# A change to a kernel

A Trainium2 kernel in raw Bass. Each change is traced through the code before it is run; then its result is given, and at the end why.

## The inputs

From the reference program:

~~~python
kernel_name = 'mk_conv_seq_d1_conv_nchw256_r4_849ad8'
_drawn_inputs = setup_inputs
def setup_inputs(seed: int=0):
    np.random.seed(seed)
    _w = jnp.asarray
    def _rec_inputs():
        import jax
        import jax.numpy as jnp
        _gk = jax.random.key(seed)
        x = -0.0003957 + 1 * jax.random.normal(jax.random.fold_in(_gk, 1), (16, 64, 56, 56), jnp.float32)
        return x
    x = _rec_inputs()
    def _L0_conv_setup():
        import jax, jax.numpy as jnp
        import numpy as np
        EPS = 1e-05
        CG_GROUPS = 4
        CG_ALPHA = 2.0
        def conv3x3(x, w, stride=1):
            return jax.lax.conv_general_dilated(x, w, window_strides=(stride, stride), padding=((1, 1), (1, 1)), dimension_numbers=('NCHW', 'OIHW', 'NCHW'))
        def qconv_cg(x, w, theta):
            cin = x.shape[1]
            base = cin // CG_GROUPS
            yp = conv3x3(x[:, :base], w[:, :base])
            yr = conv3x3(x[:, base:], w[:, base:])
            d = jax.nn.sigmoid(CG_ALPHA * (yp - theta[None, :, None, None]))
            return yp + d * yr
        def bn(x, gamma, beta, mean, var):
            inv = gamma * jax.lax.rsqrt(var + EPS)
            return x * inv[None, :, None, None] + (beta - mean * inv)[None, :, None, None]
        key = jax.random.key(seed)
        k0, k1, k2 = jax.random.split(key, 3)
        C = 64
        x = jax.random.normal(k0, (16, C, 56, 56), jnp.float32)
        scale = 1.0 / np.sqrt(C * 9)
        w_a = jax.random.normal(k1, (C, C, 3, 3), jnp.float32) * scale
        w_b = jax.random.normal(k2, (C, C, 3, 3), jnp.float32) * scale
        z = jnp.zeros((C,), jnp.float32)
        o = jnp.ones((C,), jnp.float32)
        return dict(x=x, w_a=w_a, theta_a=z, gamma_a=o, beta_a=z, mean_a=z, var_a=o, w_b=w_b, theta_b=z, gamma_b=o, beta_b=z, mean_b=z, var_b=o)
    _L0_conv_all = _L0_conv_setup()
    _L0_conv_in = {k: v for k, v in _L0_conv_all.items() if k in ('w_a', 'theta_a', 'gamma_a', 'beta_a', 'mean_a', 'var_a', 'w_b', 'theta_b', 'gamma_b', 'beta_b', 'mean_b', 'var_b')}
    del _L0_conv_all
    return {'x': x, 'L0_conv_w_a': _L0_conv_in['w_a'], 'L0_conv_theta_a': _L0_conv_in['theta_a'], 'L0_conv_gamma_a': _L0_conv_in['gamma_a'], 'L0_conv_beta_a': _L0_conv_in['beta_a'], 'L0_conv_mean_a': _L0_conv_in['mean_a'], 'L0_conv_var_a': _L0_conv_in['var_a'], 'L0_conv_w_b': _L0_conv_in['w_b'], 'L0_conv_theta_b': _L0_conv_in['theta_b'], 'L0_conv_gamma_b': _L0_conv_in['gamma_b'], 'L0_conv_beta_b': _L0_conv_in['beta_b'], 'L0_conv_mean_b': _L0_conv_in['mean_b'], 'L0_conv_var_b': _L0_conv_in['var_b']}
def setup_inputs(seed=0):
    import zlib
    import numpy as np
    out = dict(_drawn_inputs(seed))
    spreads = {'L0_conv_theta_a': (0.0, 0.428),
     'L0_conv_gamma_a': (1.0, 0.2),
     'L0_conv_beta_a': (0.0, 0.1),
     'L0_conv_mean_a': (0.0, 0.1),
     'L0_conv_var_a': (1.0, 0.2),
     'L0_conv_theta_b': (0.0, 0.352),
     'L0_conv_gamma_b': (1.0, 0.2),
     'L0_conv_beta_b': (0.0, 0.1),
     'L0_conv_mean_b': (0.0, 0.1),
     'L0_conv_var_b': (1.0, 0.2)}
    factors = {}
    for name, (base, spread) in spreads.items():
        noise = np.random.default_rng([zlib.crc32(name.encode()), seed]).standard_normal(out[name].shape)
        drawn = base * np.exp(spread * noise) if base else spread * noise
        out[name] = jnp.asarray(drawn.astype(out[name].dtype))
    for name, factor in factors.items():
        out[name] = (out[name] * factor).astype(out[name].dtype)
    return out
~~~

## The kernel

This version passes the check below.

~~~python
from contextlib import ExitStack
import concourse.bass as bass
from concourse import mybir
ALU = mybir.AluOpType
ACT = mybir.ActivationFunctionType
F32 = mybir.dt.float32
F32R = mybir.dt.float32r
P = 128
EPS = 1e-5
ALPHA = 2.0
GROUPS = 4
TAPS = 3
BANK = 512
GR = 16
ROWS = 2 * GR
BLK, BLK_B = 8, 9
SHORT, SHORT_PAIRS = 7, 2
YR_BANKS, YP_BANKS = 5, 3
TURNS = ((0, 1, 2, 3), (0, 3, 2, 1), (1, 0, 3, 2), (2, 1, 0, 3))
ROUND = len(TURNS)
OFFSET = (2, 0, 6, 12)
EARLY = 3
WARM = 7
W_BANK, W_STEPS = 4, (40, 50)
XH_IMGS, X_IMGS, H_IMGS, MIX, Z_RING, OUT_RING = 4, 5, 4, 4, 4, 4
MARGIN = 8
SOON = 4
def gated_conv_pair_kernel(nc, x, w_a, theta_a, gamma_a, beta_a, mean_a, var_a,
                           w_b, theta_b, gamma_b, beta_b, mean_b, var_b, out):
    B, C, H, W = x.shape
    assert C == GROUPS * GR and GROUPS * ROWS == P and B % 2 == 0
    SLOTS = H // 2
    XS = SLOTS + 1
    PITCH = W + 1
    HALF = BLK // 2
    HRING = H_IMGS * SLOTS
    EDGE = BLK
    assert BLK_B * PITCH - 1 <= BANK and SLOTS == 3 * BLK + HALF == 3 * BLK_B + 1 and B % EDGE == 0
    a_slots = []
    for pair in range(B // 2):
        size = SHORT if pair < SHORT_PAIRS else BLK
        for img in (2 * pair, 2 * pair + 1):
            a_slots += [[(img, t, size)] for t in range(0, SLOTS - size + 1, size)]
        if SLOTS % size:
            assert SLOTS % size == HALF
            a_slots.append([(2 * pair, SLOTS - HALF, HALF), (2 * pair + 1, SLOTS - HALF, HALF)])
    NA = len(a_slots)
    a_of = {(img, t): n for n, parts in enumerate(a_slots) for img, first, k in parts
            for t in range(first, first + k)}
    NB, NE = 3 * B, B // EDGE
    second = []
    for img in range(B):
        second += [("b", 3 * img + r) for r in range(3)]
        if img == EDGE:
            second.append(("e", 0))
    second[-4:] = [second[-3], second[-2], second[-4], second[-1], ("e", 1)]
    def b_slots(n):
        return n // 3, 1 + n % 3 * BLK_B, BLK_B
    def a_needed(blk):
        kind, n = blk
        if kind == "e":
            return a_of[(n + 1) * EDGE - 1, SLOTS - 1] + 1
        img, s0, k = b_slots(n)
        return max(a_of[img, t] for t in range(s0 - 1, s0 + k)) + 1
    order, place = [], {}
    for n in range(NA + len(second)):
        na = sum(kind == "a" for kind, m in order)
        nb = len(order) - na
        ready = nb < len(second) and na >= a_needed(second[nb]) and place["a", a_needed(second[nb]) - 1] + MARGIN <= n
        blk = second[nb] if na == NA or ready and order[-1][0] == "a" else ("a", na)
        place[blk] = n
        order.append(blk)
    TOTAL = len(order)
    assert TOTAL % ROUND == 0
    AHEAD = sum(kind == "a" for kind, n in order[:2 * ROUND])
    def turn(g, b):
        return TURNS[g].index(b % ROUND)
    def visited(g, visit):
        return visit // ROUND * ROUND + TURNS[g][visit % ROUND]
    def visits(g, b):
        return b // ROUND * ROUND + turn(g, b) + 1
    def bank_groups(b):
        return sorted(range(1, GROUPS), key=lambda g: turn(g, b) * 18 + OFFSET[g])
    def group_before(g, b):
        if g == 0 or g == bank_groups(b)[0]:
            return None
        return bank_groups(b)[bank_groups(b).index(g) - 1]
    def slots_of(blk):
        kind, n = blk
        return BLK_B if kind == "b" else EDGE if kind == "e" else sum(k for img, t, k in a_slots[n])
    def leading(blk):
        return 1 - slots_of(blk) % 2
    second_of = {blk: n for n, blk in enumerate(second)}
    def residual_done(img):
        return second_of["b", 3 * img + 2] + 1
    IN_BANK = (TOTAL - 3, TOTAL - 2)
    BY_TWO = len(second) - 2
    edge_sources = [n for n, parts in enumerate(a_slots) if parts[0][1] == 0 or parts[0][1] + parts[0][2] == SLOTS]
    chunks = []
    for parts in a_slots:
        img, t, k = parts[0]
        last = XS if t + k + HALF >= SLOTS else t + k + 1
        chunks.append((img, t + 1 if t else 0, last) if len(parts) == 1 else None)
    def chunks_needed(n):
        return sum(c is not None for c in chunks[:n + 1])
    with ExitStack() as ctx:
        def sb(name, shape, dt=F32):
            return ctx.enter_context(nc.sbuf_tensor(name, shape, dt))
        def sem(name):
            return ctx.enter_context(nc.semaphore(name))
        x32 = sb("x32", [P, X_IMGS * XS, W])
        x_hi = sb("x_hi", [P, XH_IMGS, 1 + XS * PITCH + 1], F32R)
        x_lo = sb("x_lo", [P, XH_IMGS, 1 + XS * PITCH + 1], F32R)
        h_hi = sb("h_hi", [P, 1 + HRING * PITCH + 1], F32R)
        h_lo = sb("h_lo", [P, 1 + HRING * PITCH + 1], F32R)
        mix = sb("mix", [P, MIX, BLK_B * W])
        z = sb("z", [P, Z_RING, BLK * W])
        rows_out = sb("rows_out", [P, OUT_RING, BLK_B * W])
        EDGE_COLS = 1 + EDGE * PITCH + 1
        NAT, PAD = C * TAPS * TAPS, (TAPS + 1) * TAPS * C * 2
        early = sb("early", [P, 2 * (NAT + PAD)])
        w_nat = [early[0:C, k * NAT:(k + 1) * NAT].rearrange("o (i a b) -> o i a b", a=TAPS, b=TAPS)
                 for k in range(2)]
        w_pad = [early[0:C, 2 * NAT + k * PAD:2 * NAT + (k + 1) * PAD].rearrange(
            "o (r b i q) -> o r b i q", r=TAPS + 1, b=TAPS, q=2) for k in range(2)]
        e_hi = sb("e_hi", [P, 2, EDGE_COLS], F32R)
        e_lo = sb("e_lo", [P, 2, EDGE_COLS], F32R)
        x_edge = early[:, 0:EDGE * W]
        w_hi = [sb(f"w_hi{k}", [P, 2 * TAPS, P], F32R) for k in range(2)]
        w_lo = [sb(f"w_lo{k}", [P, 2 * TAPS, P], F32R) for k in range(2)]
        w_edge_hi = sb("w_edge_hi", [P, 2 * TAPS, P], F32R)
        w_edge_lo = sb("w_edge_lo", [P, 2 * TAPS, P], F32R)
        ident = sb("ident", [C, C])
        prm_rows = sb("prm_rows", [10, C])
        prm_dup = sb("prm_dup", [10, C, 2])
        prm = sb("prm", [P, 2, 5])
        veps = sb("veps", [P, 2])
        rvar = sb("rvar", [P, 2])
        rstd0 = sb("rstd0", [P, 2])
        sq = sb("sq", [P, 2])
        corr = sb("corr", [P, 2])
        rstd = sb("rstd", [P, 2])
        inv = sb("inv", [P, 2])
        mi = sb("mi", [P, 2])
        shift = sb("shift", [P, 2])
        gate_bias = sb("gate_bias", [P, 2])
        probe = sb("probe", [P, 2])
        psum_flat = ctx.enter_context(nc.psum_tensor("acc", [P, 8 * BANK], F32))
        psum = psum_flat[:].rearrange("p (b n) -> p b n", n=BANK)
        w_landed = [sem(f"w_landed{c}") for c in "ab"]
        prm_landed = sem("prm_landed")
        ident_ready = sem("ident_ready")
        wpad_ready = sem("wpad_ready")
        wpad_odd_ready = sem("wpad_odd_ready")
        zeros_ready = sem("zeros_ready")
        warm_done = sem("warm_done")
        wt_ready = sem("wt_ready")
        whi_ready = sem("whi_ready")
        wlo_ready = sem("wlo_ready")
        prmdup_ready = sem("prmdup_ready")
        prmT_ready = sem("prmT_ready")
        rvar_ready = sem("rvar_ready")
        rstd0_ready = sem("rstd0_ready")
        prm_chain = sem("prm_chain")
        consts_ready = sem("consts_ready")
        xpads_zero = sem("xpads_zero")
        xcols_zero = sem("xcols_zero")
        probe_zero = sem("probe_zero")
        zlast_ready = sem("zlast_ready")
        hpads_zero = sem("hpads_zero")
        x_first = [sem(f"x_first{n}") for n in range(2)]
        x_second = sem("x_second")
        x_landed = [sem(f"x_landed{n}") for n in range(X_IMGS)]
        xhi0_ready = sem("xhi0_ready")
        xhi_ready = sem("xhi_ready")
        xlo_ready = sem("xlo_ready")
        visit_done = [sem(f"visit_done{g}") for g in range(GROUPS)]
        gate_ready = sem("gate_ready")
        gated_ready = sem("gated_ready")
        za_ready = sem("za_ready")
        zb_ready = sem("zb_ready")
        summed_ready = sem("summed_ready")
        hhi_ready = sem("hhi_ready")
        hlo_ready = sem("hlo_ready")
        out_ready = sem("out_ready")
        out_stored = [sem(f"out_stored{n}") for n in range(OUT_RING)]
        wedge_zero = sem("wedge_zero")
        wedge_ready = sem("wedge_ready")
        ecols_zero = sem("ecols_zero")
        edges_ready = sem("edges_ready")
        x_edge_landed = [sem(f"x_edge_landed{n}") for n in range(NE)]
        def slots(tile, t, k):
            return tile[:, 1 + t * PITCH:1 + (t + k) * PITCH].rearrange("p (s w) -> p s w", w=PITCH)
        def rows_of(bank, blk):
            first, k = bank * BANK, slots_of(blk)
            if leading(blk):
                at = psum_flat[:, first:first + k * PITCH]
            elif bank:
                at = psum_flat[:, first - 1:first - 1 + k * PITCH]
            else:
                return psum_flat[:, 0:k * PITCH].rearrange("p (s w) -> p s w", w=PITCH)[:, :, :W]
            return at.rearrange("p (s w) -> p s w", w=PITCH)[:, :, 1:]
        def yr_rows(b):
            return rows_of(b % YR_BANKS, order[b])
        def yp_rows(b):
            return rows_of(YR_BANKS + b % YP_BANKS, order[b])
        def mixed(b):
            return mix[:, b % MIX, 0:slots_of(order[b]) * W]
        def mix_rows(b):
            return mixed(b).rearrange("p (s w) -> p s w", w=W)
        def z_of(n):
            return z[:, n % Z_RING, 0:slots_of(("a", n)) * W]
        z_last = z[:, NA % Z_RING, 0:EDGE * W]
        def out_of(m):
            return rows_out[:, m % OUT_RING, 0:slots_of(second[m]) * W]
        def in_middle(tile, n):
            parts = a_slots[n]
            img, s, k = parts[0]
            t = (img % H_IMGS) * SLOTS + s
            if len(parts) == 1:
                return slots(tile, t, k)[:, :, 1:1 + W]
            pair = slots(tile, (img % H_IMGS) * SLOTS, 2 * SLOTS).rearrange("p (i s) w -> p i s w", i=2)
            return pair[:, :, s:s + k, 1:1 + W]
        def as_block(tile, n):
            if len(a_slots[n]) == 1:
                return tile.rearrange("p (s w) -> p s w", w=W)
            return tile.rearrange("p (i s w) -> p i s w", i=2, w=W)
        def x_chunk(n):
            img, s0, s1 = chunks[n]
            t = (img % X_IMGS) * XS
            return x32[:, t + s0:t + s1, :]
        def split_chunk(tile, n):
            img, s0, s1 = chunks[n]
            return slots(tile[:, img % XH_IMGS], s0, s1 - s0)[:, :, 1:1 + W]
        def edges_kept(eng, n):
            img, t, k = a_slots[n][0]
            img += len(a_slots[n]) - 1
            if n in edge_sources and img >= H_IMGS:
                kept = a_of[img - H_IMGS, t if t == 0 else SLOTS - 1]
                eng.wait_ge(edges_ready, 2 * (edge_sources.index(kept) + 1))
        block = ctx.enter_context(nc.Block())
        x_rows = x.rearrange("b c (s q) w -> b q c s w", q=2)
        out_rows = out.rearrange("b c (s q) w -> b q c s w", q=2)
        def rows_at(tile, slot0, dram, img, q, s0, s1):
            if q == 0:
                lo, hi, back = max(s0, 1), s1, 1
            else:
                lo, hi, back = s0, min(s1, SLOTS), 0
            return tile[q:P:2, slot0 + lo:slot0 + hi, :], dram[img, 1 - q, :, lo - back:hi - back, :]
        def load_x(eng, img, s0, s1, done, parities=(0, 1)):
            for q in parities:
                to, src = rows_at(x32, (img % X_IMGS) * XS, x_rows, img, q, s0, s1)
                eng.dma_start(to, src).then_inc(done, 16)
        def store_half(eng, m, q):
            kind, n = second[m]
            if kind == "e":
                to = out[n * EDGE:(n + 1) * EDGE, :, 0 if q else H - 1].rearrange("b c w -> c b w")
            else:
                img, s0, k = b_slots(n)
                to = out_rows[img, 1 - q, :, s0 - 1 + q:s0 - 1 + q + k]
            eng.dma_start(to, rows_out[q:P:2, m % OUT_RING, 0:slots_of(second[m]) * W].rearrange(
                "p (s w) -> p s w", w=W)).then_inc(out_stored[m % OUT_RING], 16)
        @block.sync
        def _(sp):
            def store(m):
                sp.wait_ge(out_ready, m + 1)
                for q in range(1 if m >= BY_TWO else 2):
                    store_half(sp, m, q)
            def load_x_edge(n):
                for q, row in ((0, H - 1), (1, 0)):
                    sp.dma_start(x_edge[q:P:2].rearrange("p (b w) -> p b w", w=W),
                                 x[n * EDGE:(n + 1) * EDGE, :, row].rearrange("b c w -> c b w")
                                 ).then_inc(x_edge_landed[n], 16)
            sp.dma_start(w_nat[0].rearrange("o i a b -> o (i a b)"),
                         w_a.rearrange("o i a b -> o (i a b)")).then_inc(w_landed[0], 16)
            sp.wait_ge(xpads_zero, 1)
            load_x(sp, 0, 0, SHORT + 1, x_first[0], (0,))
            load_x(sp, 0, SHORT + 1, 2 * SHORT + 1, x_second, (0,))
            load_x(sp, 0, 2 * SHORT + 1, XS, x_landed[0])
            sp.wait_ge(xpads_zero, 2)
            load_x(sp, 1, 0, SHORT + 1, x_first[1])
            sp.dma_start(w_nat[1].rearrange("o i a b -> o (i a b)"),
                         w_b.rearrange("o i a b -> o (i a b)")).then_inc(w_landed[1], 16)
            load_x(sp, 1, SHORT + 1, XS, x_landed[1])
            for img in range(2, X_IMGS):
                load_x(sp, img, 0, XS, x_landed[img])
            sp.wait_ge(wt_ready, 4)
            load_x_edge(0)
            for m, (kind, n) in enumerate(second):
                if kind == "b" and n % 3 == 0 and 0 < n and n // 3 - 1 + X_IMGS < B:
                    img = n // 3 - 1
                    sp.wait_ge(zb_ready, residual_done(img))
                    load_x(sp, img + X_IMGS, 0, XS, x_landed[img % X_IMGS])
                if kind == "b" and n == 3 * EDGE + 6:
                    sp.wait_ge(zb_ready, second_of["e", 0] + 1)
                    load_x_edge(1)
                store(m)
            for n in range(OUT_RING):
                sp.wait_ge(out_stored[n], 32 * len(range(n, len(second), OUT_RING)))
        @block.gpsimd
        def _(pool):
            nc.gpsimd.memset(h_lo[:, 0:BANK].bitcast(F32), 0.0).then_inc(zeros_ready, 1)
            nc.gpsimd.memset(ident[:], 0.0).then_inc(ident_ready, 1)
            pool.wait_ge(ident_ready, 1)
            nc.gpsimd.affine_select(out=ident[:], in_=ident[:], compare_op=ALU.not_equal, fill=1.0,
                                    base=0, pattern=[[-1, C]], channel_multiplier=1
                                    ).then_inc(ident_ready, 1)
            rows = [theta_a, gamma_a, beta_a, mean_a, var_a, theta_b, gamma_b, beta_b, mean_b, var_b]
            for n, v in enumerate(rows):
                pool.dma_start(prm_rows[n:n + 1, :], v.rearrange("(a c) -> a c", a=1)
                               ).then_inc(prm_landed, 16)
            for n, t in enumerate((h_hi, h_lo)):
                if t is h_lo:
                    pool.wait_ge(zeros_ready, 1)
                    pool.wait_ge(warm_done, 1)
                nc.gpsimd.memset(t[:, 0:1].bitcast(F32), 0.0)
                nc.gpsimd.memset(t[:, 1::PITCH].bitcast(F32), 0.0).then_inc(hpads_zero, 2)
            for n, t in enumerate((w_edge_hi, w_edge_lo)):
                nc.gpsimd.memset(t[:].bitcast(F32), 0.0).then_inc(wedge_zero, 1)
                pool.wait_ge(wedge_zero, n + 1)
                pool.wait_ge((whi_ready, wlo_ready)[n], 4)
                for c in range(2):
                    nc.gpsimd.tensor_copy(t[:, c * TAPS:(c + 1) * TAPS, c:P:2],
                                          (w_hi[1], w_lo[1])[n][:, c * TAPS:(c + 1) * TAPS, c:P:2]
                                          ).then_inc(wedge_ready, 1)
            for t in (e_hi, e_lo):
                nc.gpsimd.memset(t[:].bitcast(F32), 0.0).then_inc(ecols_zero, 1)
            pool.wait_ge(ecols_zero, 2)
            for n in edge_sources:
                img, s, k = a_slots[n][0]
                if img == EDGE and s == 0:
                    for g in range(GROUPS):
                        pool.wait_ge(visit_done[g], visits(g, place["e", 0]))
                pair = len(a_slots[n])
                for tile, h, ready in ((e_hi, h_hi, hhi_ready), (e_lo, h_lo, hlo_ready)):
                    pool.wait_ge(ready, (n + 1) * (2 if tile is e_lo else 1))
                    at, to = (SLOTS - 1, tile[:, 0]) if s else (0, tile[:, 1])
                    src = slots(h, (img % H_IMGS) * SLOTS, pair * SLOTS).rearrange("p (i s) w -> p i s w", i=pair)
                    nc.gpsimd.tensor_copy(slots(to, img % EDGE, pair), src[:, :, at]).then_inc(edges_ready, 1)
            m = len(second) - 1
            pool.wait_ge(za_ready, NA + 1)
            pool.wait_ge(x_edge_landed[NE - 1], 32)
            pool.wait_ge(out_stored[m % OUT_RING], 32 * (m // OUT_RING))
            nc.gpsimd.tensor_tensor(out_of(m), z_last, x_edge[:, :], ALU.add).then_inc(zlast_ready, 1)
        @block.tensor
        def _(pe):
            def weights(k, c, bank):
                pe.wait_ge(wpad_ready, 4 + 2 * k + 1 + c)
                pe.wait_ge(wpad_odd_ready, 2 * k + 1 + c)
                for dx in range(TAPS):
                    to = psum[:, bank, dx * P:(dx + 1) * P].rearrange("p (c q) -> p q c", q=2)
                    for mq in range(2):
                        last = pe.transpose(
                            to[:, mq], w_pad[k][:, 2 * c - mq + 1, dx].rearrange("o i q -> o (i q)"),
                            ident[:])
                last.then_inc(wt_ready, 1)
            pe.wait_ge(zeros_ready, 1)
            for n in range(WARM):
                mm = pe.matmul(psum[:, 0, :], h_lo[:, 0:P], h_lo[:, 0:BANK], start=True, stop=True)
            mm.then_inc(warm_done, 1)
            pe.wait_ge(ident_ready, 2)
            for c in range(2):
                weights(0, c, 6 + c)
            pe.wait_ge(warm_done, 1)
            def moving(blk, part, c, dx, g):
                kind, n = blk
                rows = slice(g * ROWS, (g + 1) * ROWS)
                back = 1 - leading(blk)
                if kind == "a":
                    tile = (x_hi, x_lo)[part]
                    parts = a_slots[n]
                    img, s, k = parts[0]
                    at = back + (s + c) * PITCH + dx
                    if len(parts) == 1:
                        return tile[rows, img % XH_IMGS, at:at + k * PITCH - back]
                    return tile[rows, img % XH_IMGS:img % XH_IMGS + 2, at:at + k * PITCH]
                if kind == "e":
                    return (e_hi, e_lo)[part][rows, c, dx:dx + EDGE * PITCH]
                img, s, k = b_slots(n)
                at = back + ((img % H_IMGS) * SLOTS + s - 1 + c) * PITCH + dx
                return (h_hi, h_lo)[part][rows, at:at + k * PITCH - back]
            def sums(bank, blk):
                kind, n = blk
                to = psum[:, bank, 0:slots_of(blk) * PITCH - 1 + leading(blk)]
                if kind == "a" and len(a_slots[n]) == 2:
                    return to.rearrange("p (i w) -> p i w", i=2)
                return to
            UNITS = 2 * TAPS * 3
            SPARE = SHORT * PITCH - 1
            def unit(g, b, u):
                kind, n = blk = order[b]
                hi, lo = {"a": (w_hi[0], w_lo[0]), "b": (w_hi[1], w_lo[1]), "e": (w_edge_hi, w_edge_lo)}[kind]
                kind3, tap = divmod(u, 2 * TAPS)
                part, w = ((0, hi), (0, lo), (1, hi))[kind3]
                c, dx = divmod(tap, TAPS)
                bank = YR_BANKS + b % YP_BANKS if g == 0 else b % YR_BANKS
                alone = g == 0
                return pe.matmul(sums(bank, blk), w[g * ROWS:(g + 1) * ROWS, tap],
                                 moving(blk, part, c, dx, g),
                                 start=(u == 0 and (alone or g == bank_groups(b)[0])),
                                 stop=(u == UNITS - 1 and (alone or g == bank_groups(b)[-1])))
            def begins(g, visit):
                return UNITS * visit + (0 if g == 0 and visit < EARLY else OFFSET[g])
            steps = {}
            for g in (1, 2, 3, 0):
                for visit in range(TOTAL):
                    for u in range(UNITS):
                        steps.setdefault(begins(g, visit) + u, []).append((g, visit, u))
            for step in sorted(steps):
                if step == 24:
                    pe.wait_ge(prmdup_ready, 2)
                    pe.transpose(psum[:, 7, 0:10], prm_dup[:].rearrange("n c q -> n (c q)"),
                                 ident[0:10, 0:10]).then_inc(prmT_ready, 1)
                if step in W_STEPS:
                    c = W_STEPS.index(step)
                    if c:
                        pe.wait_ge(wlo_ready, 3)
                    else:
                        pe.wait_ge(rvar_ready, 1)
                    weights(1, c, W_BANK)
                for g in (2, 3):
                    if step < OFFSET[g]:
                        if step == 0:
                            pe.wait_ge(xhi0_ready, 1)
                            pe.wait_ge(whi_ready, 1)
                        pe.matmul(psum[:, g - 1, 0:SPARE], w_hi[0][g * ROWS:(g + 1) * ROWS, 0],
                                  x_hi[g * ROWS:(g + 1) * ROWS, 0, 1:1 + SPARE], start=True, stop=True)
                for g, visit, u in steps[step]:
                    b = visited(g, visit)
                    kind, n = blk = order[b]
                    if u == 0 and g == bank_groups(b)[0]:
                        if kind == "a":
                            if n == 0:
                                pe.wait_ge(xhi0_ready, 1)
                                pe.wait_ge(whi_ready, 1)
                            else:
                                pe.wait_ge(xhi_ready, chunks_needed(n) - 1)
                        else:
                            pe.wait_ge(hhi_ready, a_needed((kind, n)))
                            if (kind, n) == ("b", 0):
                                pe.wait_ge(hpads_zero, 4)
                            if kind == "e":
                                pe.wait_ge(edges_ready, 2 * (edge_sources.index(a_needed(blk) - 1) + 1))
                                pe.wait_ge(wedge_ready, 4)
                        if b >= YR_BANKS:
                            pe.wait_ge(gated_ready, b - YR_BANKS + 1)
                    if b == 0 and g == 1 and u == TAPS:
                        pe.wait_ge(whi_ready, 2)
                    if b == 0 and g == 1 and u == 2 * TAPS:
                        pe.wait_ge(wlo_ready, 2)
                    if u == 4 * TAPS and g == bank_groups(b)[0]:
                        if kind == "a":
                            pe.wait_ge(xlo_ready, chunks_needed(n))
                        else:
                            pe.wait_ge(hlo_ready, 2 * a_needed((kind, n)))
                    if u == 0 and group_before(g, b):
                        pe.wait_ge(visit_done[group_before(g, b)], visits(group_before(g, b), b))
                    if g == 0 and u == 0 and b >= YP_BANKS:
                        pe.wait_ge(gate_ready, b - YP_BANKS + 1)
                        was, m = order[b - YP_BANKS]
                        if was == "a":
                            pe.wait_ge(za_ready, m + 1)
                        else:
                            pe.wait_ge(zb_ready, second_of[was, m] + 1)
                    if g == 0 and u == 0 and b == 1:
                        pe.wait_ge(wlo_ready, 2)
                    if g == 0 and u == 0 and b == 2:
                        pe.wait_ge(rvar_ready, 1)
                    if u == 0 and b == 4 and g == bank_groups(b)[0]:
                        pe.wait_ge(whi_ready, 4)
                        pe.wait_ge(wlo_ready, 4)
                    mm = unit(g, b, u)
                    if u == UNITS - 1:
                        mm.then_inc(visit_done[g], 1)
        @block.scalar
        def _(act):
            def weights_hi(k, c, bank):
                act.wait_ge(wt_ready, 2 * k + c + 1)
                nc.scalar.activation(w_hi[k][:, c * TAPS:(c + 1) * TAPS].rearrange("p t m -> p (t m)"),
                                     psum[:, bank, 0:TAPS * P], ACT.Copy).then_inc(whi_ready, 1)
            def weights_odd(k):
                act.wait_ge(w_landed[k], 16)
                for lo, hi in ((0, 2), (2, 3)):
                    nc.scalar.activation(w_pad[k][:, lo:hi, :, :, 1],
                                         w_nat[k][:, :, lo:hi].rearrange("o i a b -> o a b i"),
                                         ACT.Copy).then_inc(wpad_odd_ready, 1)
            def split_hi(n):
                if chunks[n] is None:
                    return
                img, s0, s1 = chunks[n]
                if img == 1 and s0 == 0:
                    act.wait_ge(x_first[1], 32)
                elif img == 0 and s0 == SHORT + 1:
                    act.wait_ge(x_second, 32)
                elif s0 == (2 * SHORT + 1, SHORT + 1, 0)[min(img, 2)]:
                    act.wait_ge(x_landed[img % X_IMGS], 32 * (img // X_IMGS + 1))
                nc.scalar.activation(split_chunk(x_hi, n), x_chunk(n), ACT.Copy).then_inc(xhi_ready, 1)
            act.wait_ge(xpads_zero, 1)
            load_x(nc.scalar, 0, 0, SHORT + 1, x_first[0], (1,))
            load_x(nc.scalar, 0, SHORT + 1, 2 * SHORT + 1, x_second, (1,))
            weights_odd(0)
            act.wait_ge(xcols_zero, 1)
            for c in range(2):
                weights_hi(0, c, 6 + c)
            split_hi(1)
            split_hi(2)
            act.wait_ge(probe_zero, 1)
            nc.scalar.activation(probe[:, 0:1], probe[:, 0:1], ACT.Sqrt)
            for n in range(3, SOON):
                split_hi(n)
            weights_odd(1)
            act.wait_ge(rvar_ready, 2)
            nc.scalar.activation(rstd0[:], rvar[:], ACT.Sqrt).then_inc(rstd0_ready, 1)
            nc.scalar.activation(probe[:, 1:2], probe[:, 1:2], ACT.Sigmoid)
            for n in range(SOON, AHEAD - 2):
                split_hi(n)
            act.wait_ge(consts_ready, 1)
            def gate(b):
                kind, n = order[b]
                k = 0 if kind == "a" else 1
                act.wait_ge(visit_done[0], visits(0, b))
                if b >= MIX:
                    was, m = order[b - MIX]
                    if was == "a":
                        act.wait_ge(hlo_ready, 2 * (m + 1))
                    else:
                        act.wait_ge(summed_ready, b - MIX + 1)
                nc.scalar.activation(mix_rows(b), yp_rows(b), ACT.Sigmoid, scale=ALPHA,
                                     bias=gate_bias[:, k:k + 1]).then_inc(gate_ready, 1)
                if kind == "a":
                    if n >= Z_RING:
                        act.wait_ge(summed_ready, place["a", n - Z_RING] + 1)
                    nc.scalar.activation(z_of(n).rearrange("p (s w) -> p s w", w=W), yp_rows(b), ACT.Identity,
                                         scale=inv[:, 0:1], bias=shift[:, 0:1]).then_inc(za_ready, 1)
                elif b == TOTAL - 1:
                    nc.scalar.activation(z_last.rearrange("p (s w) -> p s w", w=W), yp_rows(b), ACT.Identity,
                                         scale=inv[:, 1:2], bias=shift[:, 1:2]).then_inc(za_ready, 1)
            def finish(b):
                kind, n = order[b]
                act.wait_ge(summed_ready, b + 1)
                if kind == "a":
                    if n == 0:
                        act.wait_ge(hpads_zero, 4)
                    edges_kept(act, n)
                    nc.scalar.activation(in_middle(h_hi, n), as_block(mixed(b), n), ACT.Relu
                                         ).then_inc(hhi_ready, 1)
                    return
                m = second_of[kind, n]
                if b == TOTAL - 1:
                    nc.scalar.activation(out_of(m), out_of(m), ACT.Relu).then_inc(out_ready, 1)
                else:
                    nc.scalar.activation(out_of(m), out_of(m), ACT.Relu, bias=shift[:, 1:2]).then_inc(out_ready, 1)
                if m >= BY_TWO:
                    act.wait_ge(out_ready, m + 1)
                    store_half(nc.scalar, m, 1)
            def split_ahead(first):
                for kind, n in order[first:first + ROUND]:
                    if kind == "a":
                        split_hi(n)
            for c in range(2):
                gate(c)
                weights_hi(1, c, W_BANK)
                split_hi(AHEAD - 2 + c)
            for first in range(0, TOTAL, ROUND):
                late = first + ROUND == TOTAL
                for b in range(first if first else 2, first + ROUND - late):
                    gate(b)
                if late:
                    finish(first)
                    gate(TOTAL - 1)
                for b in range(first + late, first + ROUND):
                    finish(b)
                split_ahead(first + 2 * ROUND)
        @block.vector
        def _(dve):
            def zero_x_pads(lo, hi):
                pads = x32[:, lo * XS:hi * XS].rearrange("p (i s) w -> p i s w", s=XS)
                nc.vector.memset(pads[:, :, 0:XS:XS - 1, :], 0.0).then_inc(xpads_zero, 1)
            zero_x_pads(0, 1)
            zero_x_pads(1, X_IMGS)
            for t in (x_hi, x_lo):
                nc.vector.memset(t[:, :, 0].bitcast(F32), 0.0)
                last = nc.vector.memset(t[:, :, 1::PITCH].bitcast(F32), 0.0)
            last.then_inc(xcols_zero, 1)
            nc.vector.memset(probe[:], 0.0).then_inc(probe_zero, 1)
            def weights_even(k):
                dve.wait_ge(w_landed[k], 16)
                for lo, hi in ((0, 1), (1, 3)):
                    nc.vector.tensor_copy(w_pad[k][:, lo + 1:hi + 1, :, :, 0],
                                          w_nat[k][:, :, lo:hi].rearrange("o i a b -> o a b i")
                                          ).then_inc(wpad_ready, 1)
            for k in range(2):
                for q in range(2):
                    nc.vector.memset(w_pad[k][:, TAPS * q, :, :, q], 0.0).then_inc(wpad_ready, 1)
            weights_even(0)
            def weights_lo(k, c, bank):
                dve.wait_ge(whi_ready, 2 * k + c + 1)
                part = w_hi[k][:, c * TAPS:(c + 1) * TAPS].rearrange("p t m -> p (t m)")
                nc.vector.tensor_tensor(w_lo[k][:, c * TAPS:(c + 1) * TAPS].rearrange("p t m -> p (t m)"),
                                        psum[:, bank, 0:TAPS * P], part.bitcast(F32),
                                        ALU.subtract).then_inc(wlo_ready, 1)
            chain = [0]
            def link(ins):
                chain[0] += 1
                ins.then_inc(prm_chain, 1)
                dve.wait_ge(prm_chain, chain[0])
            def batch_norms():
                dve.wait_ge(prmT_ready, 1)
                nc.vector.tensor_copy(prm[:].rearrange("p k n -> p (k n)"), psum[:, 7, 0:10]
                                      ).then_inc(rvar_ready, 1)
                dve.wait_ge(rvar_ready, 1)
                theta, gamma, beta, mean, var = (prm[:, :, n] for n in range(5))
                link(nc.vector.tensor_scalar(veps[:], var, EPS, None, ALU.add))
                nc.vector.reciprocal(rvar[:], veps[:]).then_inc(rvar_ready, 1)
                dve.wait_ge(rstd0_ready, 1)
                link(nc.vector.tensor_tensor(sq[:], rstd0[:], rstd0[:], ALU.mult))
                link(nc.vector.tensor_tensor(corr[:], sq[:], veps[:], ALU.mult))
                link(nc.vector.tensor_scalar(corr[:], corr[:], -0.5, 1.5, ALU.mult, ALU.add))
                link(nc.vector.tensor_tensor(rstd[:], rstd0[:], corr[:], ALU.mult))
                link(nc.vector.tensor_tensor(inv[:], gamma, rstd[:], ALU.mult))
                link(nc.vector.tensor_tensor(mi[:], mean, inv[:], ALU.mult))
                link(nc.vector.tensor_tensor(shift[:], beta, mi[:], ALU.subtract))
                nc.vector.tensor_scalar(gate_bias[:], theta, -ALPHA, None, ALU.mult
                                        ).then_inc(consts_ready, 1)
            def split_lo(n):
                if chunks[n] is None:
                    return
                if n:
                    dve.wait_ge(xhi_ready, chunks_needed(n) - 1)
                else:
                    dve.wait_ge(xhi0_ready, 1)
                nc.vector.tensor_tensor(split_chunk(x_lo, n), x_chunk(n), split_chunk(x_hi, n).bitcast(F32),
                                        ALU.subtract).then_inc(xlo_ready, 1)
            dve.wait_ge(x_first[0], 32)
            nc.vector.tensor_copy(split_chunk(x_hi, 0), x_chunk(0)).then_inc(xhi0_ready, 1)
            for c in range(2):
                weights_lo(0, c, 6 + c)
            for n in range(SOON):
                split_lo(n)
            dve.wait_ge(prm_landed, 160)
            for q in range(2):
                nc.vector.tensor_copy(prm_dup[:, :, q], prm_rows[:]).then_inc(prmdup_ready, 1)
            weights_even(1)
            batch_norms()
            for n in range(SOON, AHEAD - 2):
                split_lo(n)
            for c in range(2):
                weights_lo(1, c, W_BANK)
                split_lo(AHEAD - 2 + c)
            def gated(b):
                dve.wait_ge(gate_ready, b + 1)
                last = bank_groups(b)[-1]
                dve.wait_ge(visit_done[last], visits(last, b))
                nc.vector.tensor_tensor(mix_rows(b), mix_rows(b), yr_rows(b), ALU.mult).then_inc(gated_ready, 1)
            def row_free(m):
                if m >= OUT_RING:
                    dve.wait_ge(out_stored[m % OUT_RING], 32 * (m // OUT_RING))
            def out_rows_of(m):
                return out_of(m).rearrange("p (s w) -> p s w", w=W)
            def with_input(b):
                kind, n = order[b]
                if kind == "a" or b == TOTAL - 1:
                    return
                m = second_of[kind, n]
                dve.wait_ge(gate_ready, b + 1)
                if b not in IN_BANK:
                    row_free(m)
                if kind == "e":
                    dve.wait_ge(x_edge_landed[n], 32)
                    was = x_edge.rearrange("p (s w) -> p s w", w=W)
                else:
                    img, s, k = b_slots(n)
                    t = (img % X_IMGS) * XS + s
                    was = x32[:, t:t + k, :]
                to = yp_rows(b) if b in IN_BANK else out_rows_of(m)
                nc.vector.scalar_tensor_tensor(to, yp_rows(b), inv[:, 1:2], was, ALU.mult, ALU.add
                                               ).then_inc(zb_ready, 1)
            def summed(b):
                kind, n = order[b]
                dve.wait_ge(gated_ready, b + 1)
                if kind == "a":
                    dve.wait_ge(za_ready, n + 1)
                    nc.vector.scalar_tensor_tensor(mixed(b), mixed(b), inv[:, 0:1], z_of(n), ALU.mult, ALU.add
                                                   ).then_inc(summed_ready, 1)
                else:
                    m = second_of[kind, n]
                    if b == TOTAL - 1:
                        dve.wait_ge(zlast_ready, 1)
                    else:
                        dve.wait_ge(zb_ready, m + 1)
                    if b in IN_BANK:
                        row_free(m)
                        nc.vector.scalar_tensor_tensor(out_rows_of(m), mix_rows(b), inv[:, 1:2], yp_rows(b),
                                                       ALU.mult, ALU.add).then_inc(summed_ready, 1)
                        return
                    nc.vector.scalar_tensor_tensor(out_of(m), mixed(b), inv[:, 1:2], out_of(m), ALU.mult, ALU.add
                                                   ).then_inc(summed_ready, 1)
            def low_parts(b):
                kind, n = order[b]
                if kind != "a":
                    return
                dve.wait_ge(hhi_ready, n + 1)
                edges_kept(dve, n)
                images = len(a_slots[n])
                for i in range(images):
                    part = [in_middle(h_lo, n), as_block(mixed(b), n), in_middle(h_hi, n).bitcast(F32)]
                    if images == 2:
                        part = [t[:, i] for t in part]
                    nc.vector.scalar_tensor_tensor(part[0], part[1], 0.0, part[2], ALU.max, ALU.subtract
                                                   ).then_inc(hlo_ready, 2 // images)
            def split_ahead(first):
                for kind, n in order[first:first + ROUND]:
                    if kind == "a":
                        split_lo(n)
            for first in range(0, TOTAL, ROUND):
                for b in range(first, first + 3):
                    with_input(b)
                for b in range(first, first + 3):
                    gated(b)
                    summed(b)
                with_input(first + 3)
                gated(first + 3)
                summed(first + 3)
                for b in range(first, first + ROUND):
                    low_parts(b)
                split_ahead(first + 2 * ROUND)
_PARAMS = [f"L0_conv_{n}_{c}" for c in "ab" for n in ("w", "theta", "gamma", "beta", "mean", "var")]
_INS = ["x"] + _PARAMS
def kernel(**inputs):
    import numpy as _np
    import concourse.bacc as _bacc
    from concourse import mybir as _mybir
    from concourse.bass_utils import run_bass_kernel_spmd as _run
    nc = _bacc.Bacc("TRN2", target_bir_lowering=False, num_devices=1)
    arrays, args = {}, []
    for name in _INS:
        a = _np.ascontiguousarray(inputs[name])
        arrays[f"in_{name}_dram"] = a
        args.append(nc.dram_tensor(f"in_{name}_dram", a.shape, _mybir.dt.from_np(a.dtype), kind="ExternalInput").ap())
    shape = inputs["x"].shape
    args.append(nc.dram_tensor("out_0_dram", shape, _mybir.dt.from_np(_np.dtype("float32")), kind="ExternalOutput").ap())
    gated_conv_pair_kernel(nc, *args)
    r = _run(nc, [arrays], core_ids=[0])
    return r.results[0]["out_0_dram"]
~~~

## The check

Each version is built for the chip and then run in the instruction-level simulator with its race detector on. The run must end, and the outputs must be finite and agree with the reference within bounds. A version can fail by a data race, a semaphore race, a deadlock, NaN or inf, wrong values, a read of memory that it has not written, or a refusal by the build. The simulator fills memory that was never written with NaN and refuses most reads of bytes that still belong to an earlier tile. The race detector takes semaphore waits and drains, with what follows from them, as order. Queue order serves between TensorE's matmuls and transposes, except in the row-tile case below; on another engine it does not order a compute instruction's write after an earlier compute instruction's read, whatever the distance. It also counts as data races, when nothing orders them, two engines on one PSUM bank and 32-partition quadrant, reads included; two matmuls from different row tiles of one tiling mode into one bank and quadrant; and two Pool instructions in which different Q7 cores both read or both write the same 16 partitions, the cores being counted from each operand's start partition. A wait on an engine's compute instruction covers its earlier compute instructions. Most reads of SBUF or PSUM bytes last written under another tensor's name are refused, padding included.

## Change 1, to the kernel above

~~~diff
--- before.py
+++ after.py
@@ -38,7 +38,7 @@
     assert BLK_B * PITCH - 1 <= BANK and SLOTS == 3 * BLK + HALF == 3 * BLK_B + 1 and B % EDGE == 0
     a_slots = []
     for pair in range(B // 2):
-        size = SHORT if pair < SHORT_PAIRS else BLK
+        size = SHORT if 5 <= pair < 5 + SHORT_PAIRS else BLK
         for img in (2 * pair, 2 * pair + 1):
             a_slots += [[(img, t, size)] for t in range(0, SLOTS - size + 1, size)]
         if SLOTS % size:
@@ -274,14 +274,14 @@
             sp.dma_start(w_nat[0].rearrange("o i a b -> o (i a b)"),
                          w_a.rearrange("o i a b -> o (i a b)")).then_inc(w_landed[0], 16)
             sp.wait_ge(xpads_zero, 1)
-            load_x(sp, 0, 0, SHORT + 1, x_first[0], (0,))
-            load_x(sp, 0, SHORT + 1, 2 * SHORT + 1, x_second, (0,))
-            load_x(sp, 0, 2 * SHORT + 1, XS, x_landed[0])
+            load_x(sp, 0, 0, BLK + 1, x_first[0], (0,))
+            load_x(sp, 0, BLK + 1, 2 * BLK + 1, x_second, (0,))
+            load_x(sp, 0, 2 * BLK + 1, XS, x_landed[0])
             sp.wait_ge(xpads_zero, 2)
-            load_x(sp, 1, 0, SHORT + 1, x_first[1])
+            load_x(sp, 1, 0, BLK + 1, x_first[1])
             sp.dma_start(w_nat[1].rearrange("o i a b -> o (i a b)"),
                          w_b.rearrange("o i a b -> o (i a b)")).then_inc(w_landed[1], 16)
-            load_x(sp, 1, SHORT + 1, XS, x_landed[1])
+            load_x(sp, 1, BLK + 1, XS, x_landed[1])
             for img in range(2, X_IMGS):
                 load_x(sp, img, 0, XS, x_landed[img])
             sp.wait_ge(wt_ready, 4)
@@ -386,7 +386,7 @@
                     return to.rearrange("p (i w) -> p i w", i=2)
                 return to
             UNITS = 2 * TAPS * 3
-            SPARE = SHORT * PITCH - 1
+            SPARE = BLK * PITCH
             def unit(g, b, u):
                 kind, n = blk = order[b]
                 hi, lo = {"a": (w_hi[0], w_lo[0]), "b": (w_hi[1], w_lo[1]), "e": (w_edge_hi, w_edge_lo)}[kind]
@@ -490,14 +490,14 @@
                 img, s0, s1 = chunks[n]
                 if img == 1 and s0 == 0:
                     act.wait_ge(x_first[1], 32)
-                elif img == 0 and s0 == SHORT + 1:
+                elif img == 0 and s0 == BLK + 1:
                     act.wait_ge(x_second, 32)
-                elif s0 == (2 * SHORT + 1, SHORT + 1, 0)[min(img, 2)]:
+                elif s0 == (2 * BLK + 1, BLK + 1, 0)[min(img, 2)]:
                     act.wait_ge(x_landed[img % X_IMGS], 32 * (img // X_IMGS + 1))
                 nc.scalar.activation(split_chunk(x_hi, n), x_chunk(n), ACT.Copy).then_inc(xhi_ready, 1)
             act.wait_ge(xpads_zero, 1)
-            load_x(nc.scalar, 0, 0, SHORT + 1, x_first[0], (1,))
-            load_x(nc.scalar, 0, SHORT + 1, 2 * SHORT + 1, x_second, (1,))
+            load_x(nc.scalar, 0, 0, BLK + 1, x_first[0], (1,))
+            load_x(nc.scalar, 0, BLK + 1, 2 * BLK + 1, x_second, (1,))
             weights_odd(0)
             act.wait_ge(xcols_zero, 1)
             for c in range(2):
~~~

### Trace

1. The hunks in order.
 - `size = SHORT if 5 <= pair < 5 + SHORT_PAIRS`: images 10 to 13 now get 7-slot blocks and images 0 to 3 get 8-slot blocks. This alters `a_slots`, `chunks`, `a_of`, `order`, `place`, `edge_sources`.
 - `sp` loads: the first splits of images 0 and 1 move from slots 8 and 15 to 9 and 17 (`x32`; `x_first`, `x_second`, `x_landed`).
 - `SPARE`: 398 to 456 columns (`x_hi`, PSUM banks 1 and 2).
 - `split_hi`: the start slots that choose a wait become 9, (17, 9, 0).
 - `act` loads: same new bounds for the odd partitions.

2. Counts. SLOTS=28, XS=29, PITCH=57. An 8-size pair gives 3+3+1=7 blocks; a short pair 4+4=8. NA = 6*7+2*8 = 58 as before, and `second` has 50, so TOTAL=108=27*4 and `assert TOTAL % ROUND == 0` holds. Pair starts: 0,7,14,21,28,35, then 43 and 51.

3. Does each chunk meet its load? Image 0 chunks: (0,9), (9,17), then 16+8+4=28 gives (17,29). Block 0 waits `x_first[0]` 32, one parity from each queue; chunk 1 has s0=9 and waits `x_second`; chunk 2 has s0=17 and waits `x_landed[0]`. Image 1: s0=0 waits `x_first[1]`, s0=9 waits `x_landed[1]`, which covers (17,29) too. Later images wait at s0=0. Short images 10 to 13 have chunks (0,8),(8,15),(15,22),(22,29), and s0=0 comes first. Loads and waits match; the pad memsets still precede the loads through `xpads_zero`.

4. Block 6 is now the paired one with chunk None. Is a count broken? Position 9 is the first at which `place + MARGIN <= n` holds (a1, 1+8), so AHEAD is still 8. `split_hi(6)` and `split_lo(6)` return; `split_hi(7)` takes image 2. PE asks for block 6 `xhi_ready` 5 (chunks 1 to 5) and `xlo_ready` 6, then for block 7 6 and 7. Chunks 1 to 5 come before `gate(0)`, chunk 7 after `gate(1)`. The counts agree.

5. Start-up cycles. Step 18 wants chunk 3, which ACT splits after `x_first[1]`, loaded by `sp` with no dependence on parameters. Step 24's transpose wants `prmdup_ready`, after `split_lo(0..3)`, which need only chunks 0 to 3. Step 50 wants `wlo_ready` 3, after `gate(0)`, whose group-0 visit ended at step 17. Step 90 wants chunk 7, after `gate(1)`, whose group-0 visit ended by 35. Nothing circles back.

6. Reads of `x_hi`. The spare matmul reads columns 1 to 456, slots 0 to 7; chunk 0 writes slots 0 to 8 and the memsets the pad columns, earlier on DVE than `xhi0_ready`. Block 1 ends at column 515+455=970=1+17*57, a zeroed pad. Block 6 ends at 1654=1+29*57, also zeroed, and the row holds 1655. All are written.

7. Spare in PSUM: 456 columns fit a 512 bank. Group 2 writes bank 1 and group 3 bank 2, the same row tiles that open blocks 1 and 2 with `start=True`. The Trainium skill's PSUM page says that such a first matmul clears the bank's bits over the quadrants written and overwrites, so the spare sums leave nothing behind. `rows_of` and `sums` treat 8 slots with `leading`=1 in any bank, and 7 slots with `leading`=0, bank 0 having its own branch.

8. The new order, by hand: a0..a8, m0 at 9, a9, m1 at 11, a10. m2 needs a6, 6+8=14, so a11 stands at 13 and m2 at 14. The same one-place slips occur at m14 (39), m20 (52), m26 (65). e0 (m27) is at 67. Further: a43 74, a47 82, a51 90, a54 96, m42 97, a55 98, a56 99, m43 100, a57 101, then m44 to m49 at 102 to 107.

9. Tail, where MARGIN no longer guards. Does a block wait on its own round? 103 is b(15,0), needing a55 at 98; 104 is b(15,1), needing a56 at 99: both one round back. 103 opens with group 1 in the round's second visit, when round 96 is wholly issued. 104 needs round 96, older still. 105 is b(14,2), needing a57 at 101, and opens with group 2 at step 18*104+6, while group 3's visit 103 runs to +11. Could that lock? `finish(101)` needs gates 100 to 103 (group 0 ends at +1) and summed 101, whose last group is 1, ending before 18*104. It does not need the outstanding visit. The `hlo_ready` wait comes at +18, after everything of round 100 is issued. No deadlock here.

10. `h` ring, four images. ACT writes only after `summed_ready` of its block, and DVE's earlier sums have waited on all earlier visits. So each image's first block must follow b of the image four back: a14 at 19 after m2 14; a28 at 46 after m14 39; a35 at 59 after m20 52; a39 at 66 after m23 58; a43 at 74 after m26 65; a47 at 82 after m30 73; a51 at 90 after m33 79; a54 at 96 after m36 85. All do.

11. Edges. Short blocks at t=21 are sources; `kept` uses `SLOTS - 1`, so a46 (image 12) waits for a34, the paired block of 8 and 9, and a57 waits for a42, image 11, which follows a38. Pool stalls at a28 until e0 (67). The first dependant is a43 at 74; a39 and a42 keep a24 and a27, earlier sources. No cycle.

12. `x32` ring: a split happens two rounds ahead. Image 5 (a17 at 25) splits after round 4 and needs m2, round 3; image 9 (51) after round 10, m14 in round 9; image 11 (66) after 14, m20 in 13; image 13 (82) after 18, b(8,2) and e0 in 16; image 15 (96) after 22, m33 in 19. For `x_hi`, image 4 splits after round 2, and a6, the last reader of image 0, is at 6. Image 5 splits after round 4, and later images leave seven or more blocks.

13. Forecast. No count, extent or ring order fails. A risky access is the overwriting of `h_hi` at a39, behind m23; `act.wait_ge(summed_ready, b + 1)` closes it. The nearest to a lock is position 105, closed by group 1 being the last on block 101. A pass is expected.

Verdict before the run: it passes the check (chance of passing: 93 in 100).

### Result

The version passed the check. It also gave the right result on a Trainium2 chip.

## Why change 1 passed

A near version deadlocked:

~~~text
DeadlockException: Deadlock detected!
simulate(): machine quiescent with 8 timeline(s) still parked — deadlock:
  Core 0: ACT waits for PE, PE waits for ACT.
  Core 0: ACT is stuck at I-9746 (EventSemaphore, just before kernel.py:528): visit_done0 (Sem133) is 103 and must be >= 104. PE I-8684 (Matmult, kernel.py:398) would add 1, but comes 8 instructions after I-8676, where PE is stuck; 4 more instructions would add to it.
  Core 0: PE is stuck at I-8676 (EventSemaphore, just before kernel.py:398): hhi_ready (Sem142) is 56 and must be >= 57. ACT I-9749 (Activation, kernel.py:545) would add 1, but comes 2 instructions after I-9746, where ACT is stuck; 1 more instruction would add to it.
[cut]
~~~

From that version to this one:

~~~diff
--- before.py
+++ after.py
@@ -39,5 +39,5 @@
     a_slots = []
     for pair in range(B // 2):
-        size = BLK if pair < B // 2 - SHORT_PAIRS else SHORT
+        size = SHORT if 5 <= pair < 5 + SHORT_PAIRS else BLK
         for img in (2 * pair, 2 * pair + 1):
             a_slots += [[(img, t, size)] for t in range(0, SLOTS - size + 1, size)]
~~~

The risk is at the tail. Once `na == NA`, the placing code no longer applies `MARGIN`, so a second-conv block may follow its source too closely. In every round but the last, ACT runs every `gate` before any `finish`, so a block that PE opens before a round's gates are satisfied must not need an `hhi_ready` from that round.

Position 104 is b(15,1) in both versions and needs a56 (`hhi_ready` 57). It opens with group 1 at step 18\*104, while group 0's visit 103 ends at 18\*104+1.

Recounted for the near version, a56 stands at 100. PE waits at 104 for `finish(100)`, and ACT waits in `gate(103)` for `visit_done0` 104. The message fits: the missing Matmult is 8 instructions on, four units in each of two steps.

Here `size = SHORT if 5 <= pair < 5 + SHORT_PAIRS else BLK` makes the last pair 8-slot blocks. b(14,0) then needs a52 at 92. The test `place["a", a_needed(second[nb]) - 1] + MARGIN <= n` fails at 99, so a56 takes 99 and ends a round earlier. In the near version b(14,0) needs a51 at 90 and takes 99 itself.

The rule comes from the code's loop order, and the message confirms it.

The trace in hindsight. The forecast was right. Step 9 decided it: "104 is b(15,1), needing a56 at 99: both one round back", on the order from step 8, which recounts correctly. Step 13 ranks position 105 as nearest to a lock; the near run locked at 104. Both are closed here, 105 because groups 0 and 1 finish what `finish(101)` needs before step 18\*104+6. One phrase of step 9 is false: "both one round back" holds for 103 only. Position 104 opens round 104 to 107 and a56 at 99 lies in round 96 to 99, two rounds back, which leaves more room and does not alter the verdict. The pass leaves no failure open in the load bounds, the spare matmul, the rings or the edge order.

To carry over. When block sizes move between images in a schedule built by a greedy placer, recompute the final positions and check that no block at the head of a round needs a result which another engine issues only after all of the previous round's gates.
